# A change to a kernel

A Trainium2 kernel in raw Bass. Each change is traced through the code before it is run; then its result is given, and at the end why.

## The inputs

From the reference program:

~~~python
kernel_name = 'mk_gps_d2_gnn_r8_07d691'
~~~

The reference program's inputs, by name, type and shape:

~~~text
x: float32 [2000, 256]
src: int32 [64000]
dst: int32 [64000]
edge_attr_128: float32 [64000, 128]
edge_attr_16: float32 [64000, 16]
edge_attr_4: float32 [64000, 4]
edge_weight: float32 [64000]
L0_gnn_w1: float32 [256, 64]
L0_gnn_b1: float32 [64]
L0_gnn_kw1: float32 [128, 32]
L0_gnn_kb1: float32 [32]
L0_gnn_kw2: float32 [32, 4160]
L0_gnn_kb2: float32 [4160]
L0_gnn_w2: float32 [64, 256]
L0_gnn_b2: float32 [256]
L0_gnn_g_in: float32 [256]
L0_gnn_be_in: float32 [256]
L0_gnn_m_in: float32 [256]
L0_gnn_v_in: float32 [256]
L0_gnn_g_msg: float32 [64]
L0_gnn_be_msg: float32 [64]
L0_gnn_m_msg: float32 [64]
L0_gnn_v_msg: float32 [64]
L0_gnn_g_upd: float32 [64]
L0_gnn_be_upd: float32 [64]
L0_gnn_m_upd: float32 [64]
L0_gnn_v_upd: float32 [64]
L0_gnn_g_out: float32 [256]
L0_gnn_be_out: float32 [256]
L0_gnn_m_out: float32 [256]
L0_gnn_v_out: float32 [256]
L0_mix_w_qkv: float32 [256, 768]
L0_mix_b_qkv: float32 [768]
L0_mix_kln_g: float32 [32]
L0_mix_kln_b: float32 [32]
L0_mix_vln_g: float32 [32]
L0_mix_vln_b: float32 [32]
L0_mix_w1: float32 [256, 256]
L0_mix_b1: float32 [256]
L0_mix_w2: float32 [256, 256]
L0_mix_b2: float32 [256]
L0_ffn_weight: float32 [256, 256]
L0_ffn_bias: float32 [256]
L1_gnn_W_up0: float32 [64, 64]
L1_gnn_W_up1: float32 [64, 64]
L1_gnn_M1: float32 [16, 64]
L1_gnn_M2: float32 [64, 64]
L1_gnn_M3: float32 [64, 64]
L1_gnn_M4: float32 [64, 256]
L1_gnn_W_lin0: float32 [64, 64]
L1_gnn_W_lin1: float32 [64, 64]
L1_gnn_Wsc0: float32 [64, 64]
L1_gnn_Wsc1: float32 [64, 64]
L1_gnn_Wc0: float32 [64, 5]
L1_gnn_Wc1: float32 [64, 4]
L1_gnn_WB0: float32 [64, 64]
L1_gnn_WB1: float32 [64, 64]
L1_gnn_gamma0: float32 [64]
L1_gnn_beta0: float32 [64]
L1_gnn_gamma1: float32 [64]
L1_mix_Wqkv: float32 [1536, 256]
L1_mix_Wout: float32 [256, 512]
L1_mix_bout: float32 [256]
L1_ffn_attention_mask: float32 [8, 1, 1, 512]
L1_ffn_wr: float32 [256, 1]
L1_ffn_br: float32 [1]
L1_ffn_w1: float32 [256, 1024]
L1_ffn_b1: float32 [1024]
L1_ffn_w2: float32 [1024, 256]
L1_ffn_b2: float32 [256]
~~~

## The kernel

This version passes the check below. Parts that the changes do not touch are left out, as marked.

~~~python
from contextlib import ExitStack
import concourse.bass as bass
from concourse import mybir
F32 = mybir.dt.float32
I32 = mybir.dt.int32
F32R = mybir.dt.float32r
BF16 = mybir.dt.bfloat16
ALU = mybir.AluOpType
ACT = mybir.ActivationFunctionType
AX = mybir.AxisListType
P = 128
N, D, E = 2000, 256, 64000
NT = (N + P - 1) // P
NPAD = NT * P
LAST = N - (NT - 1) * P
ET = E // P
WIN = 8
NW = N + WIN
H = 64
# ... lines 20 to 23 left out
NB = QT // QB
XT_ = QT + 2
CH = H + 1 + KH
# ... lines 27 to 31 left out
ETP = 512
# ... lines 33 to 40 stand in the diff
OCT = 8 * P
NSLOT = 3
NCH = 500
EPS = 1e-5
SMALL = 1720
NA = 2
ARENA = 32256
RING = 7744
SEL = N // 2 - 1
RSQ0 = 1597463040
class Area:
    def __init__(self, tensor, start, end):
        self.tensor, self.at, self.end = tensor, start, end
    def take(self, n):
        a = self.at
        self.at += n
        assert self.at <= self.end, (self.at, self.end)
        return self.tensor[:, a:a + n]
def build(nc, A, out):
    ctx = ExitStack()
    with ctx:
        def sb(name, cols, dt=F32, parts=P):
# ... lines 63 to 65 left out
        arena = sb("arena", ARENA)
        ring = sb("ring", RING)
        XT = sb("XT", 2 * NPAD)[:, :].rearrange("p (k n) -> p k n", k=2)
        src = sb("src", ET, I32)
# ... lines 70 to 80 left out
        ps = ctx.enter_context(nc.psum_tensor("ps", [P, 8, 512], F32))
        sm = Area(small, 0, SMALL)
        ident = sm.take(P)
# ... lines 84 to 104 left out
        boc = sm.take(2)
        bvec = sm.take(2)
        l1v = sm.take(6).rearrange("p (v c) -> p v c", v=3)
        mvo = sm.take(4).rearrange("p (k s) -> p k s", k=2)
        sto = sm.take(2 * 4 * 6).rearrange("p (k c s) -> p k c s", k=2, c=4)
        ss = sm.take(2)
        nrm = sm.take(2)
        osc = sm.take(2)
        obi = sm.take(2)
        brc = sm.take(1)
        fb1 = sm.take(8)
# ... lines 116 to 122 stand in the diff
        def cols(off, k=2):
            return arena[:, off:off + k * NPAD].rearrange("p (k n) -> p k n", k=k)
        YT = cols(0)
        ROW = rows(4096)
        YROW = rows(8192)
# ... lines 128 to 130 left out
        MT = arena[0:H, 16384:16384 + NPAD]
# ... lines 132 to 150 left out
        AFT = r0.take(2 * 160).rearrange("p (b e) -> p b e", b=2)
# ... lines 152 to 167 left out
        wkv1 = a2.take(2048).rearrange("p (k c) -> p k c", k=2)
        GM1 = a2.take(512).rearrange("p (g c) -> p g c", g=2)
# ... lines 170 to 179 left out
        KVM1 = arena[:, 30336:30848].rearrange("p (g c) -> p g c", g=4)
        K1 = [ring[:, 6720:7232], arena[:, 29824:30336]]
        VN1 = ring[:, 7232:7744]
# ... lines 183 to 189 stand in the diff
        SS = a3.take(3 * 8 * 32).rearrange("p (o s k w) -> p o s k w", o=3, s=8, k=4)
        OH = a3.take(8 * WIN).rearrange("p (s w) -> p s w", s=8)
        a3b = Area(arena, 26752, 29824)
        R1 = a3b.take(OCT // 2)
        R2 = a3b.take(OCT // 2)
        R3 = a3b.take(OCT // 2)
# ... lines 196 to 216 stand in the diff
        fw2 = r4.take(2048).rearrange("p (m c) -> p m c", m=8)
        OUTR = XT.rearrange("p k n -> p (k n)").rearrange("p (t d) -> p t d", d=D)
        junk = XT[:, 0, 0:N]
        mtab = nc.dram_tensor("mtab", [NPAD, H], F32, kind="Internal").ap()
        utab = nc.dram_tensor("utab", [NPAD, D], F32, kind="Internal").ap()
        lod = nc.dram_tensor("lod", [ET], F32, kind="Internal").ap()
        S = {n: sem(n) for n in (
            "s_zero", "s_idx", "s_bnl", "s_const", "s_x0", "s_x1", "s_x2", "s_w0", "s_lod", "s_lo", "s_npass", "s_dve", "s_span",
            "s_bnvar", "s_bnstd", "s_bn", "s_lt", "s_msg", "s_mt", "s_mtr", "s_mrow", "s_mtab",
            "s_wc", "s_kv", "s_kvc", "s_mx", "s_vstd", "s_kvt", "s_kvm", "s_A", "s_Am",
            "s_G", "s_Gm", "s_bv", "s_bvm", "s_h1", "s_h1e", "s_mm", "s_moe", "s_mo",
            "s_e", "s_relu", "s_tr", "s_rc", "s_mask", "s_seg", "s_oc", "s_aff", "s_ae", "s_con", "s_conc",
# ... lines 229 to 237 left out
        rowT, row, lnvar, lnstd, lny, colT, col, xtd = lnr
# ... lines 239 to 241 left out
        g1l = [sem(f"g1l{k}") for k in range(NSLOT)]
        block = ctx.enter_context(nc.Block())
        NLOAD = {}
        def fills(n, of, slots):
            return len(range(n % slots, of, slots))
# ... lines 247 to 255 left out
        def _(sp):
# ... lines 257 to 270 left out
            ld(src[:, :], A["src_l"], "s_const")
            ld(ewt[:, :], A["ew"], "s_const")
            ld(mask32, A["mask32"], "s_const")
# ... lines 274 to 280 stand in the diff
                           (w2m.rearrange("p k c -> p (k c)"), "w2m"), (W2S.rearrange("p q j -> p (q j)"), "W2S"),
# ... lines 282 to 288 left out
            sp.dma_start(LO[:, :], lod.rearrange("(a n) -> a n", a=1).broadcast_to([P, ET])).then_inc(S["s_lo"], 16)
            sp.wait_ge(S["s_mrow"], 2)
            sp.dma_start(mtab.rearrange("(t p) h -> p t h", p=P), MROW).then_inc(S["s_mtab"], 16)
            npass = vload(sp)
            sp.wait_ge(colT[0], 8)
            with sp.Fori(0, npass) as j:
# ... lines 295 to 297 left out
                for k in range(3):
                    sp.wait_ge(eal[k], (j + 1) * fills(k, QT, 3) * 16)
                    sp.sem_inc(S["s_step"], 1)
            sp.wait_ge(S["s_ue"], 4)
            for d_, n_ in ((wkv1.rearrange("p k c -> p (k c)"), "wkv1"), (wq1.rearrange("p k c -> p (k c)"), "wq1"),
                           (woT.rearrange("p k c -> p (k c)"), "woT"), (bu.rearrange("p k c -> p (k c)"), "bu"),
                           (m1, "m1"), (m2, "m2"), (m3, "m3"), (m4, "m4"), (mask64, "mask64")):
# ... lines 305 to 311 stand in the diff
            sp.dma_start(shv.rearrange("p t k -> p (t k)"), A["sh"]).then_inc(S["s_utab"], 16)
# ... lines 313 to 337 left out
        def _(pool):
# ... lines 339 to 349 left out
            with pool.Fori(0, npass) as j:
                for n in range(NQ):
# ... lines 352 to 363 stand in the diff
                if v:
                    for i in range(NT // 2):
                        act.wait_ge(rowT[v], i + 1)
                        act.activation(ROW[:, 2 * i:2 * i + 2, :].rearrange("p t d -> p (t d)"),
                                       ps[:, 4 + i % 4, :], ACT.Copy).then_inc(row[v], 1)
                act.wait_ge(lnvar[v], 1)
                act.activation(std, var, ACT.Sqrt).then_inc(lnstd[v], 1)
            def cols_out(v):
                for i in range(NT // 2):
                    c, k = divmod(i, 2)
                    act.wait_ge(colT[v], i + 1)
                    act.activation(YT[:, k, 512 * c:512 * c + 512], ps[:, i % 4, :], ACT.Copy).then_inc(col[v], 1)
# ... lines 376 to 477 left out
            for i in range(NT // 2):
                act.wait_ge(S["s_up"], i + 1)
                act.activation(UPR[:, 2 * i:2 * i + 2, :].rearrange("p t d -> p (t d)"), ps[:, 4 + i % 4, :],
                               ACT.Copy).then_inc(S["s_upr"], 1)
# ... lines 482 to 485 left out
            def collect(j, n, par):
                act.wait_ge(S["s_seg1"], j * NQ + n + 3)
                act.wait_ge(S["s_turn"], j * (NQ + 1) + n + 1)
                act.activation(EV[:, par, :], ps[:, 4, 0:D], ACT.Copy).then_inc(S["s_ev"], 1)
            def squares(u):
                for h in range(8):
                    q = act.activation(SQ1[:, 64 * h:64 * h + 64], ps[:, 6, 64 * h:64 * h + 64], ACT.Square,
# ... lines 493 to 522 stand in the diff
            act.sem_inc(S["s_ev"], 2)
            act.sem_inc(S["s_v1n"], 1)
            with act.Fori(0, npass) as j:
                for at, layer_ in enumerate((0, 1, 2, 0, 1, 0)):
                    silu(j, at, layer_)
                for o in range(NO):
                    silu(j, 3 * o + 6, 2)
# ... lines 530 to 569 stand in the diff
        @block.tensor
        def _(pe):
            def to_rows(v):
# ... lines 573 to 581 stand in the diff
                                              XT[:, k, (2 * i + t) * P:(2 * i + t + 1) * P], ident)
                    tr.then_inc(rowT[v], 1)
            def to_cols(v):
                for i in range(NT // 2):
                    c, k = divmod(i, 2)
                    pe.wait_ge(lny[v], 4 * c + 4)
                    if i >= 4:
                        pe.wait_ge(col[v], i - 3)
                    for t in range(4):
                        tr = pe.transpose(ps[:, i % 4, t * P:(t + 1) * P], YROW[:, 4 * c + t, k * P:(k + 1) * P], ident)
                    tr.then_inc(colT[v], 1)
            pe.wait_ge(S["s_const"], 16 * NLOAD["s_const"])
# ... lines 594 to 809 left out
            def weights(j, n, quad, octet):
                pe.wait_ge(S["s_prod"], j * NQ + n + 3)
                if octet is not None:
                    pe.wait_ge(S["s_silu"], j * MLPS + (3 * octet + 4 if octet else 3))
                for a in range(2):
                    c = (2 * quad + a) * P
                    for h in range(2):
                        hs = slice(h * H, (h + 1) * H)
                        mm = pe.matmul(ps[:, 2 + h, a * D:(a + 1) * D], R3[hs, c:c + P], m4[hs, :], start=True, stop=True)
                mm.then_inc(S["s_tpw"], 1)
            def segment(j, n, par, slot):
                pe.wait_ge(S["s_prod"], j * NQ + n + 4)
                pe.wait_ge(S["s_ev"], j * NQ + n + 2)
                q = Q[:, par, :, :].rearrange("p t (b c) -> p t b c", c=H)
                for k in range(4):
                    for t in range(4):
                        o = ps[32 * t:32 * t + WIN, 4, 0:D].rearrange("p (b c) -> p b c", c=H)
                        x = q[:, t, 0:4, :]
                        if k:
                            o, x = o[:, 0:k + 1:k, :], q[:, t, k + 3:8:4 - k, :]
                        mm = pe.matmul(o, SS[:, slot // 2, slot % 2 * 4 + t, k, :], x, start=(k == 0), stop=(k == 3),
                                       skip_group_check=True)
                mm.then_inc(S["s_seg1"], 1)
            def turn(j, n, par):
                pe.wait_ge(S["s_ev"], j * NQ + n + 3)
                pe.wait_ge(S["s_rmw1"], j * 4 * (NQ + 2) + 4 * (n + 2) + 1)
                for h in range(NA):
# ... lines 837 to 854 stand in the diff
                        mm = pe.matmul(ps[:, 7, g * P:(g + 1) * P], VN1[0:r, g * P:(g + 1) * P],
# ... lines 856 to 874 stand in the diff
                weights(j, 0, 0, 0)
                for o in range(NO):
                    n = 2 * o
                    weights(j, n + 1, 1, None)
                    layer(j, 3 * o + 6, o + 1, 2)
# ... lines 880 to 963 stand in the diff
                    pe.wait_ge(S["s_out"], t - 3)
                for m in range(8):
                    mm = pe.matmul(ps[:, 4 + t % 4, 0:D], HT[:, m, t * P:(t + 1) * P], fw2[:, m, :],
                                   start=(m == 0), stop=(m == 7))
                mm.then_inc(S["s_yy"], 1)
        @block.vector
        def _(dve):
            links = [0]
            def link(ins):
                links[0] += 1
                ins.then_inc(S["s_dve"], 1)
                dve.wait_ge(S["s_dve"], links[0])
            def layer_norm(v):
                for t in range(NT):
                    if v:
                        dve.wait_ge(row[v], t // 2 + 1)
                    elif t in (0, 4, 8):
                        dve.wait_ge(S[f"s_x{t // 4}"], 16 * NLOAD[f"s_x{t // 4}"])
# ... lines 982 to 1145 left out
            for i in range(8):
# ... lines 1147 to 1150 left out
                ins.then_inc(S["s_ff"], 1)
            dve.wait_ge(S["s_ff"], 8)
            dve.sem_inc(xtd[2], 1)
            layer_norm(2)
            dve.wait_ge(S["s_w1"], 16 * NLOAD["s_w1"])
# ... lines 1156 to 1160 left out
            dve.memset(acc1[:, 0:1, :], 0.0).then_inc(S["s_acc1"], 1)
            dve.wait_ge(S["s_acc1"], 2)
            link(dve.tensor_copy(base[:, :], LO[:, :]))
            dve.wait_ge(S["s_utab"], UT)
            dve.sem_inc(S["s_prod"], 3)
            dve.sem_inc(S["s_rmw1"], 1)
            with dve.Fori(0, npass) as j:
                per = 4 + 2 * NO
                b0 = npass * (2 + 2 * NB)
                dve.memset(turned, 0.0)
                dve.memset(ps[:, 4, 0:D], 0.0)
                dve.memset(EV[:, 1, :], 0.0)
                windows(b0 + j * per + 1)
                def select(t0, o, slot, step):
# ... lines 1175 to 1184 left out
                def add1(n, t, first):
                    if t == 0:
                        dve.wait_ge(S["s_turn"], j * (NQ + 1) + n + 3)
                    a = acc1[:, :, bass.ds(first[t], WIN)]
                    dve.wait_ge(S["s_rmw1"], j * 4 * (NQ + 2) + 4 * (n + 2) + t + 1)
                    dve.tensor_tensor(a, a, sums(t), ALU.add).then_inc(S["s_rmw1"], 1)
                def products(par, slot, part):
                    tp = ps[:, 2:4, :].rearrange("p h (a b c) -> p (h a) b c", a=2, b=4)
# ... lines 1193 to 1197 left out
                    return dve.tensor_tensor(q[:, :, 3 * part - 2:3 * part + 1, :],
                                             tp[:, :, part + 1:part + 2, :].broadcast_to([P, 4, 3, H]), x[:, :, 1:4, :],
                                             ALU.mult)
# ... lines 1201 to 1210 stand in the diff
                        dve.wait_ge(S["s_v1s"], c + 1)
                        dve.tensor_tensor(xk, xk, VS1[:, 1, :], ALU.mult).then_inc(S["s_vnf"], 1)
                        dve.wait_ge(S["s_vnf"], 12 * c + 1)
                        dve.tensor_scalar(yk.bitcast(I32), xk.bitcast(I32), 1, None,
                                          ALU.arith_shift_right).then_inc(S["s_vnf"], 1)
# ... lines 1216 to 1238 stand in the diff
                    for t in range(4):
# ... lines 1240 to 1246 left out
                        add1(n, t, first)
# ... lines 1248 to 1294 stand in the diff
            link(ins)
# ... lines 1296 to 1302 stand in the diff
            link(dve.reciprocal(osc, nrm))
# ... lines 1304 to 1330 stand in the diff
                if t:
                    link(dve.tensor_scalar(junk[:, 0:t * P], WB[:, 0:t * P], w, 0.0, ALU.is_ge, ALU.add,
                                           accum_out=cnt3[:, 0, t:t + 1]))
                link(dve.tensor_scalar(junk[:, t * P:N], WB[:, t * P:N], w, 0.0, ALU.is_gt, ALU.add,
                                       accum_out=cnt3[:, 1, t:t + 1]))
                link(dve.scalar_tensor_tensor(junk[:, 0:P], WB[:, t * P:(t + 1) * P], w, ltm, ALU.is_equal, ALU.mult,
                                              accum_out=cnt3[:, 2, t:t + 1]))
# ... lines 1338 to 1340 left out
            link(dve.tensor_tensor(mw, mw, wcol, ALU.mult))
            for t in range(NT):
                dve.wait_ge(S["s_yy"], t + 1)
                o = OUTR[:, t, :]
                link(dve.tensor_tensor(o, ps[:, 4 + t % 4, 0:D], fb2, ALU.add))
                link(dve.scalar_tensor_tensor(o, o, mw[:, t:t + 1], ROW[:, t, :], ALU.mult, ALU.add))
                dve.tensor_tensor(o, o, YROW[:, t, :], ALU.add).then_inc(S["s_out"], 1)
def kernel(**inputs):
    import numpy as np
# ... lines 1350 to 1352 left out
    perm = np.concatenate([np.arange(64)] + [64 + 3 * np.arange(64) + x for x in range(3)])
# ... lines 1354 to 1356 left out
    def colv(v):
        return np.ascontiguousarray(v.reshape(-1, 128).T)
    def twice(v):
        return np.concatenate([v, v])
    def blocks(parts):
        a = np.zeros((128, 2, 128), np.float32)
        for n, b in enumerate(parts):
            r = 64 * (n % 2)
            a[r:r + 64, n // 2, r:r + 64] = b
        return a.reshape(128, 256)
    A = {}
# ... lines 1368 to 1386 left out
    pat = np.zeros((2, 128, 2, 128), np.float32)
# ... lines 1388 to 1424 left out
    A["b2c"] = colv(m("b2")[perm])
    A["wfT"] = kt(np.ascontiguousarray(I["L0_ffn_weight"].T[perm][:, perm]))
# ... lines 1427 to 1433 stand in the diff
        a[:w.shape[0], :64] = w
        a[64:64 + w.shape[0], :64] = w
        return a
# ... lines 1437 to 1443 stand in the diff
    A["l1v"] = np.concatenate([colv(gam), colv(bet), colv(is0)], 1)
    Wqkv = I["L1_mix_Wqkv"][:, perm]
    A["wq1"] = kt(Wqkv[0:512])
    A["wkv1"] = kt(np.ascontiguousarray(Wqkv[512:].T))
# ... lines 1448 to 1454 stand in the diff
    A["fw2"] = kt(np.ascontiguousarray(f("w2")[:, perm]))
    A["fb2"] = np.tile(f("b2")[perm], (128, 1))
# ... lines 1457 to 1469 left out
~~~

## The check

Each version is built for the chip and then run in the instruction-level simulator with its race detector on. The run must end, and the outputs must be finite and agree with the reference within bounds. A version can fail by a data race, a semaphore race, a deadlock, NaN or inf, wrong values, a read of memory that it has not written, or a refusal by the build. The simulator fills memory that was never written with NaN and refuses most reads of bytes that still belong to an earlier tile. The race detector takes semaphore waits and drains, with what follows from them, as order. Queue order serves between TensorE's matmuls and transposes, except in the row-tile case below; on another engine it does not order a compute instruction's write after an earlier compute instruction's read, whatever the distance. It also counts as data races, when nothing orders them, two engines on one PSUM bank and 32-partition quadrant, reads included; two matmuls from different row tiles of one tiling mode into one bank and quadrant; and two Pool instructions in which different Q7 cores both read or both write the same 16 partitions, the cores being counted from each operand's start partition. A wait on an engine's compute instruction covers its earlier compute instructions. Most reads of SBUF or PSUM bytes last written under another tensor's name are refused, padding included.

## Change 1, to the kernel above

~~~diff
--- before.py
+++ after.py
@@ -33,8 +33,10 @@
 ROUND = 24
 ROUNDS = -(-ET // ROUND)
 QR = ROUND // 4
-NQ = ROUNDS * QR
-NO = NQ // 2
+NQ = ET // 4
+NO = -(-NQ // 2)
+MT1 = 5
+Y1AT = [MT1 * NT + 12 + 4 * i for i in range(8)]
 MLPS = 3 * NO + 6
 RBS = ROUNDS + 1
 UT = 80
@@ -116,7 +118,6 @@
         wcol = sm.take(NT)
         cnt3 = sm.take(3 * NT).rearrange("p (c t) -> p c t", c=3)
         mw = sm.take(NT)
-        wr = sm.take(2)
         wmean = sm.take(32)
         def rows(off):
             return arena[:, off:off + NT * D].rearrange("p (t d) -> p t d", d=D)
@@ -183,7 +184,7 @@
         AM1 = ring[:, 6720:7744].rearrange("p (g c) -> p g c", g=4)
         SQ1 = wfT.rearrange("p k c -> p (k c)")
         acc1 = arena[:, 4096:4096 + NA * NPAD].rearrange("p (h n) -> p h n", h=NA)
-        a3 = Area(arena, 4096 + NA * NPAD, 23552)
+        a3 = Area(arena, 4096 + NA * NPAD, 19456)
         G1 = a3.take(NSLOT * 4 * D).rearrange("p (g s c) -> p g s c", g=NSLOT, s=4)
         Q = a3.take(2 * 4 * 8 * H).rearrange("p (g s c) -> p g s c", g=2, s=4)
         EV = a3.take(2 * D).rearrange("p (g c) -> p g c", g=2)
@@ -196,21 +197,22 @@
         RBF = a3b.take(3 * OCT // 2).rearrange("p (g e) -> p g e", g=3)
         r3 = Area(ring, 0, 2432)
         shv = r3.take(ETP * 4).rearrange("p (t k) -> p t k", k=4)
-        AR = arena[:, 18432:22528].rearrange("p (t b c) -> p t b c", b=4, c=64)
-        BR = arena[:, 26752:30848].rearrange("p (t b c) -> p t b c", b=4, c=64)
-        TMP = [arena[:, 22528 + 512 * i:23040 + 512 * i].rearrange("p (t c) -> p t c", c=64) for i in range(4)]
-        BT = cols(12320)
-        Y1 = cols(8192)
-        OT = cols(18432)
+        SQA = arena[:, 8192:8192 + 8 * NCH].rearrange("p (q b n) -> p q b n", q=2, b=4)
+        LIN = arena[:, 23552:23552 + 4 * NCH].rearrange("p (q v n) -> p q v n", q=2, v=2)
+        VV = arena[:, 25600:25600 + 2 * NCH].rearrange("p (q n) -> p q n", q=2)
+        TP = ring[:, 6720:6720 + 2 * NCH].rearrange("p (q n) -> p q n", q=2)
+        BC = arena[:, 26752:26752 + 8 * NCH].rearrange("p (b n) -> p b n", b=4)
+        Y1 = cols(19456)
+        OT = cols(12288)
         HT = cols(12320, 8)
         WB = arena[:, 28704:28704 + NPAD]
         r4 = Area(ring, 2432, 6720)
         wl = vacc[:, 0:NA * P].rearrange("p (h c) -> p h c", h=NA)
-        bdb = r4.take(256).rearrange("p (k c) -> p k c", k=2)
+        bdb = r4.take(128).rearrange("p (v c) -> p v c", v=2)
         bds = r4.take(256).rearrange("p (k c) -> p k c", k=2)
-        wc = r4.take(9 * 64).rearrange("p (v c) -> p v c", v=9)
+        wc = r4.take(9)
         pat = r4.take(512).rearrange("p (a b c) -> p a b c", a=2, b=2)
-        wrb = r4.take(256).rearrange("p (k c) -> p k c", k=2)
+        wrr = r4.take(D)
         ltm = r4.take(P)
         fb2 = r4.take(256)
         fw1 = ring[:, 0:2048].rearrange("p (k c) -> p k c", k=2)
@@ -274,7 +276,7 @@
             ld(w1g.rearrange("p k h -> p (k h)"), A["w1g"], "s_const")
             for d_, n_ in ((kw1, "kw1"), (kb1c, "kb1c"), (idd, "idd"), (w2g, "w2g"), (wV[0:CH, :], "wV"),
                            (bq, "bq"), (b1c, "b1c"), (b2c, "b2c"), (bfc, "bfc"), (boc, "boc"),
-                           (l1v.rearrange("p v c -> p (v c)"), "l1v"), (brc, "brc"), (fb1, "fb1"), (wr, "wr"),
+                           (l1v.rearrange("p v c -> p (v c)"), "l1v"), (brc, "brc"), (fb1, "fb1"),
                            (bkvr, "bkvr"), (gkv, "gkv"), (bkv, "bkv"),
                            (wkv.rearrange("p k c -> p (k c)"), "wkv"), (wqT.rearrange("p k c -> p (k c)"), "wqT"),
                            (w1m.rearrange("p k c -> p (k c)"), "w1m"), (w1p.rearrange("p k c -> p (k c)"), "w1p"),
@@ -305,7 +307,7 @@
                 ld(d_, A[n_], "s_w1")
             sp.wait_ge(S["s_o0"], 8)
             for d_, n_ in ((wl.rearrange("p k c -> p (k c)"), "wl"), (bdb.rearrange("p k c -> p (k c)"), "bdb"),
-                           (bds.rearrange("p k c -> p (k c)"), "bds"), (wc.rearrange("p k c -> p (k c)"), "wc"),
+                           (bds.rearrange("p k c -> p (k c)"), "bds"), (wc, "wc"), (wrr, "wrr"),
                            (pat.rearrange("p a b c -> p (a b c)"), "pat"), (ltm, "ltm"), (fb2, "fb2"),
                            (fw2.rearrange("p m c -> p (m c)"), "fw2")):
                 ld(d_, A[n_], "s_w4")
@@ -352,12 +354,9 @@
                     pool.wait_ge(S["s_prod"], j * NQ + n + 1)
                     pool.sem_inc(S["s_step"], 1)
                     for k in range(4):
-                        if 4 * n + k < ET:
-                            pool.indirect_dma_start(G1[:, n % NSLOT, k, :], None, utab,
-                                                    bass.IndirectOffsetOnAxis(ap=src[:, 4 * n + k:4 * n + k + 1], axis=0)
-                                                    ).then_inc(g1l[n % NSLOT], 16)
-                        else:
-                            pool.dma_start(G1[0:1, n % NSLOT, k, 0:H], mtab[0:1, :]).then_inc(g1l[n % NSLOT], 16)
+                        pool.indirect_dma_start(G1[:, n % NSLOT, k, :], None, utab,
+                                                bass.IndirectOffsetOnAxis(ap=src[:, 4 * n + k:4 * n + k + 1], axis=0)
+                                                ).then_inc(g1l[n % NSLOT], 16)
         @block.scalar
         def _(act):
             def rows_and_std(v):
@@ -493,30 +492,30 @@
                                        accum_out=VS1[:, u, h:h + 1])
                 return q
             def mix1(j, n):
-                t, f = divmod(n, 7)
+                t, f = divmod(n, MT1)
                 c = j * NT + t
-                if t < NT and f == 1:
+                if t < NT and f == 0:
                     act.wait_ge(S["s_k1"], c + 1)
                     act.wait_ge(S["s_kvt1"], j * NT + max(t - 1, 0) + 1)
                     act.activation(K1[t % 2], ps[:, 6, :], ACT.Copy)
                     squares(0).then_inc(S["s_k1q"], 1)
-                if t < NT and f == 3:
+                if t < NT and f == 1:
                     act.wait_ge(S["s_v1"], c + 1)
                     squares(1).then_inc(S["s_v1q"], 1)
-                if t < NT and f == 6:
+                if t < NT and f == 4:
                     act.wait_ge(S["s_vnf"], 12 * c + 12)
                     act.wait_ge(S["s_kvt1"], c + 1)
                     for h in range(8):
                         v = act.activation(VN1[:, 64 * h:64 * h + 64], ps[:, 6, 64 * h:64 * h + 64], ACT.Identity,
                                            scale=RK1[:, 1, h:h + 1])
                     v.then_inc(S["s_v1n"], 1)
-                if n == 7 * NT + 5:
+                if n == MT1 * NT + 6:
                     act.wait_ge(S["s_A1"], j + 1)
                     for h in range(2):
                         v = act.activation(AM1[:, 2 * h:2 * h + 2, :].rearrange("p g c -> p (g c)"), ps[:, 6 + h, :],
                                            ACT.Copy)
                     v.then_inc(S["s_Am1"], 1)
-                if n == 7 * NT + 8:
+                if n == MT1 * NT + 9:
                     act.wait_ge(S["s_G1"], j + 1)
                     act.activation(GM1.rearrange("p g c -> p (g c)"), ps[:, 6, :], ACT.Copy).then_inc(S["s_Gm1"], 1)
             act.memzero(acc1[:, 1:NA, :]).then_inc(S["s_acc1"], 1)
@@ -530,40 +529,36 @@
                     collect(j, 2 * o, 0)
                     mix1(j, 2 * o)
                     silu(j, 3 * o + 7, 1)
-                    collect(j, 2 * o + 1, 1)
+                    if 2 * o + 1 < NQ:
+                        collect(j, 2 * o + 1, 1)
                     silu(j, 3 * o + 8, 0)
                     mix1(j, 2 * o + 1)
-            for i in range(NT // 2):
-                act.wait_ge(S["s_ar"], i + 1)
-                act.activation(AR[:, 2 * i:2 * i + 2, :, :].rearrange("p t b c -> p (t b c)"), ps[:, 4 + i % 4, :],
-                               ACT.Copy).then_inc(S["s_are"], 1)
-            def back(i):
-                c, k = divmod(i, 2)
-                act.wait_ge(S["s_bt"], i + 1)
-                act.activation(BT[:, k, 512 * c:512 * c + 512], ps[:, i % 4, :], ACT.Copy).then_inc(S["s_bte"], 1)
-            for i in range(4):
-                back(i)
-            for i in range(8):
-                c, o = divmod(i, 2)
-                act.wait_ge(S["s_y1"], i + 1)
-                act.activation(Y1[:, o, 512 * c:512 * c + 512], ps[:, 4 + i % 4, :], ACT.Identity,
-                               bias=boc[:, o:o + 1]).then_inc(S["s_y1e"], 1)
-            for i in range(4, 8):
-                back(i)
-            for i in range(8):
-                c, k = divmod(i, 2)
-                act.wait_ge(S["s_o"], i + 1)
-                act.activation(OT[:, k, 512 * c:512 * c + 512], ps[:, 4 + i % 4, :], ACT.Copy).then_inc(S["s_oe"], 1)
+            for q in range(2):
+                act.wait_ge(S["s_w4"], 16 * NLOAD["s_w4"])
+                act.wait_ge(S["s_ar"], 2 * q + 1)
+                a0 = ps[:, 4 * q, 0:NCH]
+                act.activation(SQA[:, q, 0, :], a0, ACT.Square).then_inc(S["s_are"], 1)
+                act.activation(LIN[:, q, 0, :], a0, ACT.Identity, bias=wc[:, 0:1], scale=wc[:, 1:2]).then_inc(S["s_are"], 1)
+                act.activation(LIN[:, q, 1, :], a0, ACT.Identity, bias=wc[:, 5:6], scale=wc[:, 6:7]).then_inc(S["s_are"], 1)
+                for b in range(1, 4):
+                    act.wait_ge(S["s_ar"], 2 * q + 1 + b // 2)
+                    act.activation(SQA[:, q, b, :], ps[:, 4 * q + b, 0:NCH], ACT.Square).then_inc(S["s_are"], 1)
             act.wait_ge(S["s_nvar"], 1)
             act.activation(nrm, nrm, ACT.Sqrt).then_inc(S["s_nstd"], 1)
+            act.wait_ge(S["s_nr"], 2)
+            for c in range(4):
+                h, q = divmod(c, 2)
+                for k in range(2):
+                    act.activation(OT[:, k, c * NCH:(c + 1) * NCH], ps[:, 4 * q + 2 * h + k, 0:NCH], ACT.Identity,
+                                   bias=obi[:, k:k + 1], scale=osc[:, k:k + 1]).then_inc(S["s_oe"], 1)
             rows_and_std(3)
             cols_out(3)
-            for c in range(4):
-                act.wait_ge(S["s_wb"], c + 1)
-                act.activation(WB[:, 512 * c:512 * c + 512], ps[:, 4 + c, :], ACT.Identity,
-                               bias=brc[:, 0:1]).then_inc(S["s_wbe"], 1)
             for i in range(32):
                 c, m = divmod(i, 8)
+                if i == 4:
+                    for c4 in range(4):
+                        act.wait_ge(S["s_wb"], c4 + 1)
+                        act.activation(WB[:, 512 * c4:512 * c4 + 512], ps[:, 4 + c4, :], ACT.Copy).then_inc(S["s_wbe"], 1)
                 act.wait_ge(S["s_hh"], i + 1)
                 act.activation(HT[:, m, 512 * c:512 * c + 512], ps[:, i % 4, :], ACT.Gelu_apprx_tanh,
                                bias=fb1[:, m:m + 1]).then_inc(S["s_he"], 1)
@@ -573,9 +568,11 @@
                 pe.wait_ge(xtd[v], 1)
                 for i in range(NT // 2):
                     if v == 3:
-                        pe.wait_ge(xtd[v], i // 2 + 1)
+                        pe.wait_ge(xtd[v], min(-(-2 * P * (i + 1) // NCH), 4))
                     if i >= 4:
                         pe.wait_ge(row[v], i - 3)
+                    elif v == 3:
+                        pe.wait_ge(S["s_oe"], 8)
                     for t in range(2):
                         for k in range(2):
                             tr = pe.transpose(ps[:, 4 + i % 4, t * D + k * P:t * D + (k + 1) * P],
@@ -837,18 +834,18 @@
                     tr = pe.transpose(turned[:, h * P:(h + 1) * P], EV[:, par, h * P:(h + 1) * P], ident)
                 tr.then_inc(S["s_turn"], 1)
             def mix1(j, n):
-                t, f = divmod(n, 7)
+                t, f = divmod(n, MT1)
                 c = j * NT + t
-                if t < NT and f in (0, 2):
+                if t < NT and f in (0, 1):
                     if f == 0:
                         pe.wait_ge(S["s_v1n"], c + 1)
                     else:
                         pe.wait_ge(S["s_k1q"], c + 1)
                     for k in range(2):
-                        mm = pe.matmul(ps[:, 6, :], YT[:, k, t * P:(t + 1) * P], wkv1[:, k, 256 * f:256 * f + 512],
+                        mm = pe.matmul(ps[:, 6, :], YT[:, k, t * P:(t + 1) * P], wkv1[:, k, 512 * f:512 * f + 512],
                                        start=(k == 0), stop=(k == 1))
                     mm.then_inc(S["s_k1" if f == 0 else "s_v1"], 1)
-                if 1 <= t <= NT and f == 1:
+                if 1 <= t <= NT and f == 2:
                     pe.wait_ge(S["s_v1n"], c + 1)
                     r = P if t < NT else LAST
                     for g in range(4):
@@ -856,19 +853,29 @@
                                        K1[(t - 1) % 2][0:r, g * P:(g + 1) * P], start=(t == 1 and g == 0), stop=(t == NT),
                                        skip_group_check=True)
                     mm.then_inc(S["s_kvt1"], 1)
-                if n == 7 * NT + 4:
+                if n == MT1 * NT + 5:
                     pe.wait_ge(S["s_kvm1"], j + 1)
                     for g in range(4):
                         mm = pe.matmul(ps[:, 6 + g // 2, (g % 2) * D:(g % 2 + 1) * D], KVM1[:, g, :], woT[:, g, :],
                                        start=True, stop=True)
                     mm.then_inc(S["s_A1"], 1)
-                if n == 7 * NT + 7:
+                if n == MT1 * NT + 8:
                     pe.wait_ge(S["s_Am1"], j + 1)
                     for c in range(2):
                         for g in range(4):
                             mm = pe.matmul(ps[:, 6, c * D:(c + 1) * D], wq1[:, g, c * P:(c + 1) * P], AM1[:, g, :],
                                            start=(g == 0), stop=(g == 3))
                     mm.then_inc(S["s_G1"], 1)
+                if n in Y1AT:
+                    i = Y1AT.index(n)
+                    c, o = divmod(i, 2)
+                    pe.wait_ge(S["s_Gm1"], j + 1)
+                    if i >= 2:
+                        pe.wait_ge(S["s_y1e"], j * 8 + i - 1)
+                    for k in range(2):
+                        mm = pe.matmul(ps[:, 6 + i % 2, :], GM1[:, k, o * P:(o + 1) * P], YT[:, k, 512 * c:512 * c + 512],
+                                       start=(k == 0), stop=(k == 1))
+                    mm.then_inc(S["s_y1"], 1)
             with pe.Fori(0, npass) as j:
                 for at, (o, layer_) in enumerate(((0, 0), (0, 1), (0, 2), (1, 0), (1, 1), (2, 0))):
                     layer(j, at, o, layer_)
@@ -880,84 +887,70 @@
                     segment(j, n, 0, 2 * (o % 3))
                     mix1(j, n)
                     turn(j, n - 1, 1)
-                    weights(j, n + 2, 0, o + 1)
+                    if n + 1 < NQ:
+                        weights(j, n + 2, 0, o + 1)
                     layer(j, 3 * o + 7, o + 2, 1)
-                    segment(j, n + 1, 1, 2 * (o % 3) + 1)
-                    mix1(j, n + 1)
+                    if n + 1 < NQ:
+                        segment(j, n + 1, 1, 2 * (o % 3) + 1)
+                        mix1(j, n + 1)
                     layer(j, 3 * o + 8, o + 3, 0)
                     turn(j, n, 0)
-                pe.wait_ge(S["s_Gm1"], j + 1)
-                turn(j, NQ - 1, 1)
+                pe.wait_ge(S["s_y1e"], (j + 1) * 8)
                 pe.wait_ge(S["s_silu"], (j + 1) * MLPS)
                 for k in range(3):
                     pe.wait_ge(rbl[k], (j + 1) * RBS * 32)
             pe.wait_ge(S["s_base1"], 1)
             pe.wait_ge(S["s_w4"], 16 * NLOAD["s_w4"])
-            for i in range(NT // 2):
-                if i >= 4:
-                    pe.wait_ge(S["s_are"], i - 3)
-                for t in range(2):
-                    for h in range(NA):
-                        mm = pe.matmul(ps[:, 4 + i % 4, t * D + h * P:t * D + (h + 1) * P],
-                                       acc1[:, h, (2 * i + t) * P:(2 * i + t + 1) * P], wl[:, h, :], start=True, stop=True)
-                mm.then_inc(S["s_ar"], 1)
-            def back(i):
-                c, k = divmod(i, 2)
-                pe.wait_ge(S["s_b"], c // 2 + 1)
-                if i >= 4:
-                    pe.wait_ge(S["s_bte"], i - 3)
-                for t in range(4):
-                    tr = pe.transpose(ps[:, i % 4, t * P:(t + 1) * P],
-                                      BR[:, 4 * c + t, 2 * k:2 * k + 2, :].rearrange("p b c -> p (b c)"), ident)
-                tr.then_inc(S["s_bt"], 1)
-            for i in range(4):
-                back(i)
-            pe.wait_ge(S["s_Gm1"], npass)
-            for i in range(8):
-                c, o = divmod(i, 2)
-                pe.wait_ge(S["s_are"], i + 5) if i < 4 else pe.wait_ge(S["s_y1e"], i - 3)
+            def half(c):
+                return slice(c * H, (c + 1) * H)
+            def span_of(h, q):
+                return slice((2 * h + q) * NCH, (2 * h + q + 1) * NCH)
+            for q in range(2):
+                for p in range(2):
+                    for h in range(2):
+                        for r in range(2):
+                            mm = pe.matmul(ps[half(h), 4 * q + 2 * p + r, 0:NCH], wl[half(r), p, half(r)],
+                                           acc1[half(r), p, span_of(h, q)], start=True, stop=True)
+                    mm.then_inc(S["s_ar"], 1)
+            for q in range(2):
+                pe.wait_ge(S["s_b"], q + 1)
                 for k in range(2):
-                    mm = pe.matmul(ps[:, 4 + i % 4, :], GM1[:, k, o * P:(o + 1) * P], YT[:, k, 512 * c:512 * c + 512],
-                                   start=(k == 0), stop=(k == 1))
-                mm.then_inc(S["s_y1"], 1)
-            for i in range(4, 8):
-                back(i)
-            for i in range(8):
-                c, k = divmod(i, 2)
-                pe.wait_ge(S["s_bte"], i + 1)
-                pe.wait_ge(S["s_oe"], i - 3) if i >= 4 else pe.wait_ge(S["s_y1e"], i + 5)
-                pe.matmul(ps[:, 4 + i % 4, :], bdb[:, k, :], BT[:, k, 512 * c:512 * c + 512], start=True, stop=False)
-                pe.matmul(ps[:, 4 + i % 4, :], bds[:, k, :], YT[:, k, 512 * c:512 * c + 512], start=False,
-                          stop=True).then_inc(S["s_o"], 1)
+                    for h in range(2):
+                        pe.matmul(ps[:, 4 * q + 2 * h + k, 0:NCH], bds[:, k, :], YT[:, k, span_of(h, q)],
+                                  start=True, stop=False, skip_group_check=True)
+                    for r in range(2):
+                        for h in range(2):
+                            mm = pe.matmul(ps[half(r), 4 * q + 2 * h + k, 0:NCH], bdb[half(h), min(2 * k + r, 1), :],
+                                           BC[half(h), 2 * k + r, q * NCH:(q + 1) * NCH], start=False, stop=True,
+                                           skip_group_check=True)
+                    mm.then_inc(S["s_o"], 1)
             pe.wait_ge(S["s_nr"], 1)
             for o in range(2):
                 for k in range(2):
-                    mm = pe.matmul(ps[:, 0, o:o + 1], pat[:, k, o, :], ss[:, k:k + 1], start=(k == 0), stop=(k == 1))
+                    mm = pe.matmul(ps[:, 0, NCH + o:NCH + o + 1], pat[:, k, o, :], ss[:, k:k + 1], start=(k == 0),
+                                   stop=(k == 1))
             mm.then_inc(S["s_nre"], 1)
             to_rows(3)
             to_cols(3)
-            pe.wait_ge(row[3], 8)
             pe.wait_ge(S["s_fw1"], 16)
-            for c in range(4):
-                pe.wait_ge(col[3], 2 * c + 2)
-                for k in range(2):
-                    mm = pe.matmul(ps[:, 4 + c, :], wrb[:, k, :], YT[:, k, 512 * c:512 * c + 512],
-                                   start=(k == 0), stop=(k == 1))
-                mm.then_inc(S["s_wb"], 1)
-            for i in range(4):
-                pe.wait_ge(S["s_wbe"], 4)
-                for t in range(4):
-                    tr = pe.transpose(ps[:, 4 + i, t * P:(t + 1) * P], WB[:, (4 * i + t) * P:(4 * i + t + 1) * P], ident)
-                tr.then_inc(S["s_wct"], 1)
             for i in range(32):
                 c, m = divmod(i, 8)
+                pe.wait_ge(col[3], 2 * c + 2)
+                if i == 4:
+                    pe.wait_ge(row[3], 8)
+                    pe.wait_ge(S["s_wcol"], 1)
+                    for t in range(NT):
+                        tr = pe.transpose(ps[:, 4 + t // 4, t % 4 * P:(t % 4 + 1) * P],
+                                          wcol[:, t:t + 1].broadcast_to([P, P]), ident)
+                        if t % 4 == 3:
+                            tr.then_inc(S["s_wb"], 1)
                 if i >= 4:
                     pe.wait_ge(S["s_he"], i - 3)
                 for k in range(2):
                     mm = pe.matmul(ps[:, i % 4, :], fw1[:, k, m * P:(m + 1) * P], YT[:, k, 512 * c:512 * c + 512],
                                    start=(k == 0), stop=(k == 1))
                 mm.then_inc(S["s_hh"], 1)
-            pe.wait_ge(S["s_wcol"], 4)
+            pe.wait_ge(S["s_wbe"], 4)
             for t in range(NT):
                 pe.wait_ge(S["s_he"], 8 * (t // 4) + 8)
                 if t >= 4:
@@ -1201,10 +1194,10 @@
                 for step in range(2):
                     select(0, 0, 0, step)
                 def mix1(n):
-                    t, f = divmod(n, 7)
+                    t, f = divmod(n, MT1)
                     c = j * NT + t
                     xk, tk, yk = VS1[:, 0, :], RK1[:, 0, :], RK1[:, 1, :]
-                    if t < NT and f == 4:
+                    if t < NT and f == 2:
                         dve.wait_ge(S["s_v1q"], c + 1)
                         vs = VS1.rearrange("p u h -> p (u h)")
                         dve.tensor_scalar(vs, vs, 1.0 / 64, EPS, ALU.mult, ALU.add).then_inc(S["s_v1s"], 1)
@@ -1216,23 +1209,30 @@
                         dve.wait_ge(S["s_vnf"], 12 * c + 2)
                         dve.tensor_scalar(yk.bitcast(I32), yk.bitcast(I32), -1, RSQ0, ALU.mult,
                                           ALU.add).then_inc(S["s_vnf"], 1)
-                    if t < NT and f in (4, 5):
-                        for i in ((0,), (1, 2))[f - 4]:
+                    if t < NT and f in (2, 3):
+                        for i in ((0,), (1, 2))[f - 2]:
                             dve.wait_ge(S["s_vnf"], 12 * c + 3 * i + 3)
                             dve.tensor_tensor(tk, yk, yk, ALU.mult).then_inc(S["s_vnf"], 1)
                             dve.wait_ge(S["s_vnf"], 12 * c + 3 * i + 4)
                             dve.scalar_tensor_tensor(tk, tk, -0.5, xk, ALU.mult, ALU.mult).then_inc(S["s_vnf"], 1)
                             dve.wait_ge(S["s_vnf"], 12 * c + 3 * i + 5)
                             dve.scalar_tensor_tensor(yk, tk, 1.5, yk, ALU.add, ALU.mult).then_inc(S["s_vnf"], 1)
-                    if n == 7 * NT + 3:
+                    if n == MT1 * NT + 4:
                         dve.wait_ge(S["s_kvt1"], (j + 1) * NT + 1)
                         dve.tensor_tensor(KVM1, ps[:, 7, :].rearrange("p (g c) -> p g c", g=4),
                                           mask64.unsqueeze(1).broadcast_to([P, 4, P]), ALU.mult).then_inc(S["s_kvm1"], 1)
+                    if n - 1 in Y1AT:
+                        i = Y1AT.index(n - 1)
+                        c, o = divmod(i, 2)
+                        dve.wait_ge(S["s_y1"], j * 8 + i + 1)
+                        dve.scalar_tensor_tensor(Y1[:, o, 512 * c:512 * c + 512], ps[:, 6 + i % 2, :], boc[:, o:o + 1],
+                                                 XT[:, o, 512 * c:512 * c + 512], ALU.add, ALU.add
+                                                 ).then_inc(S["s_y1e"], 1)
                 for n in range(NQ):
                     first = window_starts(4 * n - 8, 4)
                     dve.wait_ge(S["s_tpw"], j * (NQ + 1) + n + 1)
                     dve.wait_ge(S["s_seg1"], j * NQ + n + 1)
-                    dve.wait_ge(g1l[n % NSLOT], (j * (NQ // NSLOT) + n // NSLOT + 1) * 64)
+                    dve.wait_ge(g1l[n % NSLOT], (j * fills(n, NQ, NSLOT) + n // NSLOT + 1) * 64)
                     for part in range(3):
                         ins = products(n % 2, n % NSLOT, part)
                     ins.then_inc(S["s_prod"], 1)
@@ -1248,47 +1248,31 @@
                 next_windows(b0 + j * per + per)
             dve.drain().then_inc(S["s_base1"], 1)
             dve.wait_ge(S["s_w4"], 16 * NLOAD["s_w4"])
-            t0, t1, t2, t3 = TMP
-            def W(v):
-                return wc[:, v, :].unsqueeze(1).broadcast_to([P, NT // 2, 64])
-            def tt(o, a, b, op):
-                link(dve.tensor_tensor(o, a, b, op))
-            for h in range(2):
-                A_ = AR[:, h * NT // 2:(h + 1) * NT // 2, :, :]
-                B_ = BR[:, h * NT // 2:(h + 1) * NT // 2, :, :]
-                A0 = A_[:, :, 0, :]
-                dve.wait_ge(S["s_are"], 4 * h + 4)
-                tt(t0, A_[:, :, 1, :], A_[:, :, 1, :], ALU.mult)
-                tt(t1, A_[:, :, 2, :], A_[:, :, 2, :], ALU.mult)
-                tt(t0, t0, t1, ALU.add)
-                tt(t1, A_[:, :, 3, :], A_[:, :, 3, :], ALU.mult)
-                tt(t0, t0, t1, ALU.add)
-                tt(t1, A0, A0, ALU.mult)
-                tt(t2, A0, W(1), ALU.mult)
-                tt(t2, t2, W(0), ALU.add)
-                tt(t3, t1, W(3), ALU.mult)
-                tt(t2, t2, t3, ALU.add)
-                tt(t3, t0, W(4), ALU.mult)
-                tt(t2, t2, t3, ALU.add)
-                tt(t2, t2, A0, ALU.mult)
-                tt(t3, t0, W(2), ALU.mult)
-                tt(B_[:, :, 0, :], t2, t3, ALU.add)
-                tt(t2, A0, W(6), ALU.mult)
-                tt(t2, t2, W(5), ALU.add)
-                tt(t3, t1, W(7), ALU.mult)
-                tt(t2, t2, t3, ALU.add)
-                tt(t3, t0, W(8), ALU.mult)
-                tt(t2, t2, t3, ALU.add)
+            for q in range(2):
+                nodes = slice(q * NCH, (q + 1) * NCH)
+                a = [ps[:, 4 * q + b, 0:NCH] for b in range(4)]
+                q0, q1, q2, q3 = [SQA[:, q, b, :] for b in range(4)]
+                u, v, vv, tp = LIN[:, q, 0, :], LIN[:, q, 1, :], VV[:, q, :], TP[:, q, :]
+                dve.wait_ge(S["s_are"], 6 * q + 3)
+                dve.scalar_tensor_tensor(u, q0, wc[:, 3:4], u, ALU.mult, ALU.add)
+                dve.scalar_tensor_tensor(v, q0, wc[:, 7:8], v, ALU.mult, ALU.add)
+                dve.wait_ge(S["s_are"], 6 * q + 5)
+                link(dve.tensor_tensor(vv, q1, q2, ALU.add))
+                dve.wait_ge(S["s_are"], 6 * q + 6)
+                link(dve.tensor_tensor(vv, vv, q3, ALU.add))
+                link(dve.scalar_tensor_tensor(v, vv, wc[:, 8:9], v, ALU.mult, ALU.add))
+                dve.scalar_tensor_tensor(u, vv, wc[:, 4:5], u, ALU.mult, ALU.add).then_inc(S["s_bt"], 1)
                 for x in range(3):
-                    ins = dve.tensor_tensor(B_[:, :, 1 + x, :], A_[:, :, 1 + x, :], t2, ALU.mult)
-                ins.then_inc(S["s_b"], 1)
-            dve.wait_ge(S["s_y1e"], 8)
-            for k in range(2):
-                link(dve.tensor_tensor(XT[:, k, :], XT[:, k, :], Y1[:, k, :], ALU.add))
-            dve.wait_ge(S["s_oe"], 8)
-            for k in range(2):
-                for c in range(4):
-                    ins = dve.bn_stats(sto[:, k, c, :], OT[:, k, c * NCH:(c + 1) * NCH])
+                    dve.tensor_tensor(BC[:, 1 + x, nodes], a[1 + x], v, ALU.mult)
+                dve.wait_ge(S["s_bt"], 2 * q + 1)
+                dve.tensor_tensor(tp, a[0], u, ALU.mult).then_inc(S["s_bt"], 1)
+                dve.wait_ge(S["s_bt"], 2 * q + 2)
+                dve.scalar_tensor_tensor(BC[:, 0, nodes], vv, wc[:, 2:3], tp, ALU.mult, ALU.add).then_inc(S["s_b"], 1)
+            for q in range(2):
+                for k in range(2):
+                    dve.wait_ge(S["s_o"], 2 * q + k + 1)
+                    for h in range(2):
+                        ins = dve.bn_stats(sto[:, k, 2 * h + q, :], ps[:, 4 * q + 2 * h + k, 0:NCH])
             link(ins)
             for k in range(2):
                 ins = dve.bn_aggr(mvo[:, k, :], sto[:, k, :, :].rearrange("p c s -> p (c s)"))
@@ -1296,7 +1280,7 @@
             link(dve.tensor_tensor(ss, mvo[:, :, 0], mvo[:, :, 0], ALU.mult))
             dve.tensor_tensor(ss, ss, mvo[:, :, 1], ALU.add).then_inc(S["s_nr"], 1)
             dve.wait_ge(S["s_nre"], 1)
-            link(dve.tensor_copy(nrm, ps[:, 0, 0:2]))
+            link(dve.tensor_copy(nrm, ps[:, 0, NCH:NCH + 2]))
             link(dve.tensor_copy(nrm[0:H, 0:1], mvo[0:H, 0, 1:2]))
             dve.tensor_scalar(nrm, nrm, EPS, None, ALU.add).then_inc(S["s_nvar"], 1)
             dve.wait_ge(S["s_nstd"], 1)
@@ -1304,27 +1288,21 @@
             link(dve.tensor_tensor(osc, osc, l1v[:, 0, :], ALU.mult))
             link(dve.tensor_tensor(obi, mvo[:, :, 0], osc, ALU.mult))
             link(dve.tensor_tensor(obi, obi, l1v[:, 2, :], ALU.mult))
-            link(dve.tensor_tensor(obi, l1v[:, 1, :], obi, ALU.subtract))
-            dve.tensor_copy(wrb, wr.unsqueeze(2).broadcast_to([P, 2, P]))
+            dve.tensor_tensor(obi, l1v[:, 1, :], obi, ALU.subtract).then_inc(S["s_nr"], 1)
             for c in range(4):
+                dve.wait_ge(S["s_oe"], 2 * c + 2)
                 for k in range(2):
-                    xc = XT[:, k, 512 * c:512 * c + 512]
-                    ins = dve.scalar_tensor_tensor(xc, OT[:, k, 512 * c:512 * c + 512], osc[:, k:k + 1], xc, ALU.mult,
-                                                   ALU.add)
-                links[0] += 1
-                ins.then_inc(S["s_dve"], 1)
-            for c in range(4):
-                dve.wait_ge(S["s_dve"], links[0] - 3 + c)
-                for k in range(2):
-                    xc = XT[:, k, 512 * c:512 * c + 512]
-                    ins = dve.tensor_scalar(xc, xc, obi[:, k:k + 1], None, ALU.add)
+                    nodes = slice(c * NCH, (c + 1) * NCH)
+                    ins = dve.tensor_tensor(XT[:, k, nodes], Y1[:, k, nodes], OT[:, k, nodes], ALU.add)
                 ins.then_inc(xtd[3], 1)
             layer_norm(3)
-            for i in range(4):
-                dve.wait_ge(S["s_wct"], i + 1)
-                dve.tensor_copy(wcol[:, 4 * i:4 * i + 4],
-                                ps[:, 4 + i, :].rearrange("p (t c) -> p t c", c=P)[:, :, 0]).then_inc(S["s_wcol"], 1)
-            dve.wait_ge(S["s_wcol"], 4)
+            for t in range(NT):
+                dve.wait_ge(lny[3], t + 1)
+                ins = dve.scalar_tensor_tensor(junk[:, t * D % 1024:t * D % 1024 + D], YROW[:, t, :], 1.0, wrr, ALU.mult,
+                                               ALU.mult, accum_out=wcol[:, t:t + 1])
+            link(ins)
+            dve.tensor_scalar(wcol, wcol, brc[:, 0:1], None, ALU.add).then_inc(S["s_wcol"], 1)
+            dve.wait_ge(S["s_wbe"], 4)
             link(dve.memset(cnt3[:, 0, 0:1], 0.0))
             for t in range(NT):
                 w = wcol[:, t:t + 1]
@@ -1427,7 +1405,7 @@
     A["bfc"] = colv(I["L0_ffn_bias"][perm])
     g1 = lambda n: I["L1_gnn_" + n]
     A["bu"] = blocks([g1("W_up0")] + [g1("W_up1")] * 3)
-    A["bdb"] = blocks([g1("WB0")] + [g1("WB1")] * 3)
+    A["bdb"] = np.tile(np.concatenate([g1("WB0"), g1("WB1")], 1), (2, 1))
     A["bds"] = blocks([g1("Wsc0")] + [g1("Wsc1")] * 3)
     def two(w):
         a = np.zeros((128, 128), np.float32)
@@ -1437,7 +1415,7 @@
     A["m1"], A["m2"], A["m3"] = two(g1("M1")), two(g1("M2")), two(g1("M3"))
     A["m4"] = np.tile(g1("M4"), (2, 1))
     A["wl"] = blocks([g1("W_lin0")] + [g1("W_lin1")] * 3)
-    A["wc"] = np.tile(np.concatenate([g1("Wc0").T.reshape(-1), g1("Wc1").T.reshape(-1)]), (128, 1))
+    A["wc"] = np.tile(np.concatenate([g1("Wc0"), g1("Wc1")], 1), (2, 1))
     gam = np.concatenate([g1("gamma0")] + [g1("gamma1")] * 3)
     bet = np.concatenate([g1("beta0"), np.zeros(192, np.float32)])
     is0 = np.concatenate([np.ones(64, np.float32), np.zeros(192, np.float32)])
@@ -1448,7 +1426,7 @@
     A["woT"] = kt(np.ascontiguousarray(I["L1_mix_Wout"][perm].T))
     A["boc"] = colv(I["L1_mix_bout"][perm])
     f = lambda n: I["L1_ffn_" + n]
-    A["wr"] = colv(f("wr")[perm, 0])
+    A["wrr"] = np.tile(f("wr")[perm, 0], (128, 1))
     A["brc"] = np.tile(f("br"), (128, 1))
     A["fw1"] = kt(f("w1")[perm])
     A["fb1"] = colv(f("b1"))
~~~

### Trace

1. Hunks in order.
   - Constants: NQ 126→125, NO = 63, MT1 = 5, Y1AT = 92, 96, …, 120.
   - `wr` is dropped. The a3 end moves to 19456. SQA, LIN, VV, TP, BC, Y1 and OT get new places. `bdb`, `wc` and `wrr` get new shapes, with matching SP loads.
   - Pool gathers lose the padding branch.
   - ACT: mix1 phases, tail guards, a new post-loop stage with s_are, s_oe and OT, and WB written at i == 4.
   - PE: to_rows waits, mix1 phases, Y1 inside the loop on banks 6/7, tail guards, row-tiled `wl` and `bdb` matmuls on banks 0-7, the FFN loop with new `col[3]` waits, wcol transposes to banks 4-7.
   - DVE: mix1 phases, Y1 evacuation, g1l counts, products in channel layout, bn_stats from PSUM, XT update, wcol by accum_out.
   - Host: layouts of `bdb`, `wc` and `wrr`.

2. Quad counts. ET = 64000/128 = 500, so NQ = 125 and every `4 * n + k` is at most 499; dropping the branch is sound. At o = 62, n = 124. Weights run for indices 0..125, which is 126 = NQ+1 increments of s_tpw. Turns run for -1..124, also NQ+1. `weights(j, 125, …)` waits s_prod ≥ j*125+128, which is the seed 3 plus 125 products. These agree. The window lines that use `per = 4 + 2 * NO` are partly left out and are not judged.

3. Does an odd NQ break slot rotation between passes? The Pool gather at n = 0 of a second pass waits s_prod ≥ 126, so 123 products are done, indices 0..122. Slot 0 was last read by product 123. A second pass would therefore let the gather into slot 0 meet that read. It matters only with npass above 1, and the lines that compute npass are left out. It stays a possible fault.

4. mix1 pace. For tile t, PE f0 loads K and f1 loads V with `512 * f`, so columns 0:512 and 512:1024, as 256*0 and 256*2 gave. DVE f2 and f3 make 3+9 = 12 s_vnf steps; ACT f4 waits `12 * c + 12`. PE f2 of the next tile waits s_v1n ≥ c+1. The last KV product is at n = 82, KVM1 at 84, A1 at 85, AM1 at 86, G1 at 88, GM1 at 89. The chain closes.

5. Y1 in the loop. At n = 92 PE writes bank 6 after s_Gm1; DVE evacuates at n = 93. For i = 2, PE waits s_y1e ≥ 1, so DVE has read bank 6. For i = 7 (n = 120) it waits ≥ 6, and DVE finishes at 121 < 125. DVE at 93 needs only PE mix1(92), which needs product 92, so no cycle forms. The end waits `(j + 1) * 8`.

6. Space. a3 takes 3072+4096+512+768+64 = 8512 from 8192, ending at 16704, below 19456. Y1 is 19456-23552. r4 takes 128+256+9+512+256+128+256+2048 = 3593 of 4288.

7. Row-tiled `wl` products. Bank 4q+2p+r receives only row tile r, with h selecting partition halves, so two row tiles never share a bank. ACT gives six s_are per q. DVE reads PSUM after `6 * q + 6`, so ACT and DVE are not on one bank together; meanwhile ACT works on the other four banks. The polynomial matches the removed one: u = W0+W1·a0+W3·a0²+W4·vv, times a0, plus W2·vv; v uses W5..W8.

8. Output products. `bds` with start=True sets the bits on all 128 partitions of bank 4q+2h+k. `bdb` then adds from row tile h only, into half r. As the Trainium skill's PSUM page states, a matmul without first_mm adds where the bit is set. For each bank h is fixed, so row tiles do not mix. s_o = 2q+k+1 matches the bn_stats waits.

9. Normalisation and XT. The column 500:502 matmul in bank 0 follows s_nr ≥ 1, after bn_stats. ACT reads after s_nr ≥ 2. XT chunks of 500 release xtd[3] 1..4; to_rows i = 1 needs 512 columns and waits 2. PE waits s_oe 8 before writing banks 4-7. Closed.

10. Banks 0-3 at the FFN start. to_cols(3) writes `ps[:, i % 4, …]` for i = 0..7, and for `i >= 4` waits `col[v] ≥ i - 3`. Hence i = 4 refills bank 0 after col ≥ 1, and i = 7 refills bank 3 after col ≥ 4. ACT evacuates i = 4 from bank 0 with the fifth `.then_inc(col[v], 1)`.

    The FFN then issues, for i = 0, `pe.wait_ge(col[3], 2 * c + 2)` with c = 0, so col ≥ 2, and `pe.matmul(ps[:, i % 4, :], …)` into bank 0. Is any wait there that implies col ≥ 5? `s_fw1` is a DMA semaphore for a weight load. `s_he` and row[3] waits begin at i = 4. The strongest knowledge PE has is col ≥ 4, from to_cols i = 7.

    So the matmul into bank 0 is not ordered after ACT's read of YT chunk i = 4 from bank 0. The same holds for i = 1, 2, 3 against ACT reads 5, 6, 7 in banks 1, 2, 3. The removed WB loop reached `2 * c + 2` = 8 for c = 3 before the first FFN matmul, and that wait went with it.

    It also holds by timing: to_cols i = 7 may be issued when col is 4, while ACT still has four 512-column copies to do. The PSUM page says such an overlap of TensorE write and ScalarE read in one bank and quadrant raises PSUM_COLLISION, and the check counts it as a data race.

11. Rest of the tail. wcol is written by accum_out; `link(ins)` precedes the in-place add of brc, and PE waits s_wcol ≥ 1. The transposes into banks 4-7 follow row[3] ≥ 8. ACT copies WB after s_wb, DVE waits s_wbe 4, and PE waits it before the yy products. No cycle. The `junk` slots repeat every four instructions with no wait between that covers the earlier write; whether those writes count as ordered is not needed for the finding.

12. Weighing. The stage's arithmetic and most of the new semaphore counts hold. The missing ordering of step 10 exists on every schedule with a single pass: FFN matmuls 0..3 enter banks 0..3 knowing only col ≥ 4, while ACT still owes reads 4..7. Step 3 is only possible. The forecast is a data race between PE and ACT on PSUM banks 0-3 at the start of the last FFN.

Verdict before the run: it fails with a data race (chance of passing: 5 in 100).

### Result

The version deadlocked.

~~~text
DeadlockException: Deadlock detected!
simulate(): machine quiescent with 11 timeline(s) still parked — deadlock:
  Core 0: DVE waits for an instruction of its own.
  The program has branches, so an instruction said to be still to come may never run.
  Core 0: DVE is stuck at I-37874 (RegisterAlu, just after kernel.py:1045): s_oh (Sem188) is 181 and must be >= 182. DVE I-28720 (TensorCopy, kernel.py:1042) adds 1 on each pass of its loop, and DVE is stuck in that loop at I-37874; 128 more instructions would add to it.
  Core 0: SP is stuck at I-755 (DMACopy, kernel.py:261): s_base1 (Sem209) is 0 and must be >= 1. DVE I-37876 (Drain, just before kernel.py:1257) would add 1, but comes 2 instructions after I-37874, where DVE is stuck.
  Core 0: PL is stuck at I-38282 (EventSemaphore): barrier_Pool_Activation_PE_DVE_SP_gather (Sem96) is 0 and must be >= 4. SP I-38279 (Drain, just after kernel.py:337) would add 1, but comes 18 instructions after I-755, where SP is stuck
~~~

## Trying a fix

DVE alone waits for itself: `s_oh` is 181 and 182 is asked. The wait sits two instructions before the `s_base1` drain, so it is very likely that of `next_windows(b0 + j * per + per)`. SP and Pool only follow. `per = 4 + 2 * NO` fitted while NQ = 2 * NO = 126. With `NQ = ET // 4` = 125 and `NO = -(-NQ // 2)` = 63 it stays 130, but the instruction at line 1042 and 128 more supply 129 increments, which is 4 + NQ. Counting by NQ cures both printed uses of `per`; an extra increment would only pad the count. The deadlock also hides step 10's race: FFN matmuls 0 to 3 refill banks that ACT empties at `col[3]` 5 to 8, so their waits must reach those counts.

~~~diff
--- before.py
+++ after.py
@@ -936,5 +936,5 @@
             for i in range(32):
                 c, m = divmod(i, 8)
-                pe.wait_ge(col[3], 2 * c + 2)
+                pe.wait_ge(col[3], min(i + 5, 8))
                 if i == 4:
                     pe.wait_ge(row[3], 8)
@@ -1159,5 +1159,5 @@
             dve.sem_inc(S["s_rmw1"], 1)
             with dve.Fori(0, npass) as j:
-                per = 4 + 2 * NO
+                per = 4 + NQ
                 b0 = npass * (2 + 2 * NB)
                 dve.memset(turned, 0.0)
~~~

The last `s_oh` wait of the pass becomes 181, the count reached, so the drain and `s_base1` follow. The FFN waits become 5, 6, 7 and then 8. ACT finishes `cols_out(3)` before its FFN loop and needs no FFN matmul for that, so no cycle arises; 8 also covers every `2 * c + 2`. The main risk is the tail, which has not run yet: the row-tiled products, the reused `junk` slots and left-out waits. Chance of passing: 72 in 100.

The patched version failed with a data race.

~~~text
RaceCondition: Single-core race (core 0)
WRITE(XT) without proper synchronization with prior op WRITE(XT) which is DVE instruction #2332, but this WRITE is only synchronized with DVE instructions through #2320.
Prior Instruction I-38034 : DVE TensorScalarPtr wait:S[lny3]>=1 out=[dt.float32@XT_set:[[4096, 128], [1, 256]], dt.float32@small_set+1120:[[1720, 128], [1, 1]]] in=[dt.float32@arena_set+8192:[[32256, 128], [1, 256]], 1, dt.float32@ring_set+3337:[[7744, 128], [1, 256]]] op0=AluOpType.mult reverse0=False op1=AluOpType.mult reverse1=False apply_transpose=False is_tensor_scalar_addr=False is_scalar_tensor_tensor=True is_tensor_tensor_scan=False negate_second_output=False 
[cut]
~~~

### A second try, on top of the first

The first fault is gone: the run passes the DVE loop and reaches the router products, where a fault that the deadlock hid shows. The prior write, I-38034, waits `lny3` 1 and writes `small` at the first `wcol` column: it is t = 0, writing XT columns 0 to 255. The later instruction is cut off, but `t * D % 1024` names those columns next at t = 4. The DVE waits there know only instructions through #2320, not #2332, because `lny[3]` counts layer-norm work and `link(ins)` stands after the loop. Trace step 11 left this reuse open. A repair needs a wait that covers the earlier write, or an explicit drain, before each reuse, or separate bytes. XT holds 16 * 256 = 4096 columns, already viewed as `OUTR`, so each t can have its own.

~~~diff
--- before.py
+++ after.py
@@ -1299,5 +1299,5 @@
             for t in range(NT):
                 dve.wait_ge(lny[3], t + 1)
-                ins = dve.scalar_tensor_tensor(junk[:, t * D % 1024:t * D % 1024 + D], YROW[:, t, :], 1.0, wrr, ALU.mult,
+                ins = dve.scalar_tensor_tensor(OUTR[:, t, :], YROW[:, t, :], 1.0, wrr, ALU.mult,
                                                ALU.mult, accum_out=wcol[:, t:t + 1])
             link(ins)
~~~

Sixteen disjoint slots leave no repeated write in the loop, and `link(ins)` covers them all before `junk` or `OUTR` is written again. The upper half of XT is free by then: PE's transposes of it end before the row copies that `layer_norm(3)` waits for. No count or space total changes. The risk left is the unrun remainder: the broadcast `wcol` transposes, the `WB` copies, the rank counts and the final values. Chance of passing: 80 in 100.

The patched version passed the check.

The patched version passed the simulator check but was not run on a chip. The run confirms the changed count and the separate `OUTR` slots: those faults are cured with no wait added for the slots. No printed line reads the discarded products, so their order changed no output. The `col[3]` hunk was not tested alone; its waits match the bank reads. That `per` sets the `s_oh` target is inferred, since the bodies of `windows` and `next_windows` are left out; the run after the first try, which got past that wait, bears it out. What the second try says of `lny[3]` rests partly on left-out lines.

## Why change 1 failed

A wait's target must not exceed the increments that can reach its semaphore. The `per` line drew on NO, while `for n in range(NQ):` sets the trips; before the change an even NQ kept the two in step. A chip would hang too: the Trainium skill's page on debugging hangs lists unsatisfiable semaphore waits as a cause.

The second fault has another rule: the check wants two DVE writes to the same bytes ordered, and distance in the queue did not supply that here. Before the change `wcol` was filled by copies into separate columns, and each later product into `junk` went through `link`.

The trace in hindsight. Step 2 missed the cause. It recounted `s_tpw`, `s_prod` and the turns, then set `per = 4 + 2 * NO` aside as not judged. The printed lines gave the warning: they give NO = NQ // 2 with NQ even before the change, and afterwards NQ falls by one while NO does not.

Step 10's race follows from the printed code, unless the left-out load behind `s_fw1` waits for more: `pe.wait_ge(col[3], 2 * c + 2)` gives 2 at i = 0, and `to_cols` gives 4, so banks 0 to 3 may still be awaiting ACT's reads. No run reported it: the deadlock came first, and the first try mended it unseen. Step 12 wrongly ranked it first. In the patched version `min(i + 5, 8)` waits for each bank's own copy.

Step 11 saw that the `junk` slots repeat with no covering wait between and called the question not needed. It decided the second run.

Step 3's slot question for more than one pass is not settled by the runs.

To carry over. When a change alters a loop's trip count, re-derive every semaphore target that stands for it, also one built from another constant such as `2 * NO`, and check that the increments the loop now makes can reach it. Where a DVE loop reuses scratch bytes, let a wait that covers the earlier write and any read of those bytes, or an explicit drain, come before each reuse, or use separate bytes.
